# A change to a kernel

A Trainium2 kernel in Tile for eight cores. Each change is traced through the code before it is run; then its result is given, and at the end why.

## The inputs

From the reference program:

~~~python
kernel_name = 'mk_flamingo_gated_d1_seqx_r4_1e13eb'
~~~

The reference program's inputs, by name, type and shape, before any split over the cores:

~~~text
x: bfloat16 [2, 1024, 256]
ctx_1024: bfloat16 [2, 77, 256]
g_xattn: bfloat16 [1]
g_ffn: bfloat16 [1]
L0_xattn_Wq: bfloat16 [256, 512]
L0_xattn_Wk: bfloat16 [256, 512]
L0_xattn_Wv: bfloat16 [256, 512]
L0_xattn_Wo: bfloat16 [512, 256]
L0_xattn_bo: bfloat16 [256]
L0_ffn_w1: bfloat16 [1024, 256]
L0_ffn_b1: bfloat16 [1024]
L0_ffn_w2: bfloat16 [256, 1024]
L0_ffn_b2: bfloat16 [256]
~~~

## The kernel

This version passes the check below.

~~~python
from concourse import bass, mybir
from concourse.libnrt import PhysicalAddress, get_dma_mask_from_physical, logical_to_physical_core_id
BF = mybir.dt.bfloat16
F16 = mybir.dt.float16
F32 = mybir.dt.float32
ALU = mybir.AluOpType
ACT = mybir.ActivationFunctionType
AX = mybir.AxisListType
ENG = mybir.EngineType
GROUPS = [list(range(8))]
MAGIC = 12582912.0
EPS = 1e-5
N_ENG = 8
def input_shard_spec():
    return {
        "x": ("core_a", ("core_b", "hbm"), None),
        "ctx_1024": ("core_a", None, None),
        "L0_ffn_w1": (("core_a", "core_b", "hbm"), None),
        "L0_ffn_w2": (None, ("core_a", "core_b", "hbm")),
    }
def route_to_first(arm):
    rank = arm.logical % 8
    me = logical_to_physical_core_id(arm.logical % 128, arm.node_id_4 & 1, trn_type="TRN2")
    first = logical_to_physical_core_id((arm.logical - rank) % 128, arm.node_id_4 & 1, trn_type="TRN2")
    free = get_dma_mask_from_physical(me, first)
    engines = [e for e in range(16) if free >> e & 1][:N_ENG]
    assert len(engines) == N_ENG
    to = PhysicalAddress.from_phys(first)
    assert to.rid == arm.pa.rid
    return rank, to.pnc, arm.pa.rid, sum(1 << e for e in engines)
def kernel(tc, ins, outs):
    nc = tc.nc
    out = outs[0]
    x, ctx = ins["x"], ins["ctx_1024"]
    wq, wk, wv, wo = (ins["L0_xattn_" + n] for n in ("Wq", "Wk", "Wv", "Wo"))
    bo, w1, b1, w2, b2 = (ins[n] for n in ("L0_xattn_bo", "L0_ffn_w1", "L0_ffn_b1", "L0_ffn_w2", "L0_ffn_b2"))
    gx, gf = ins["g_xattn"], ins["g_ffn"]
    M, MP = 77, 80
    with (
        tc.tile_pool(name="sb", bufs=1) as sb,
        tc.tile_pool(name="ps", bufs=1, space=bass.MemoryType.PSUM) as ps,
    ):
        def T(shape, dt, name):
            return sb.tile(shape, dt, name=name)
        def B(bank, shape, dt, name):
            return ps.tile(shape, dt, name=name, tag=f"b{bank}")
        x_sb = T([128, 2, 256], BF, "x_sb")
        ctx_sb = T([MP, 256], BF, "ctx_sb")
        wq_sb, wk_sb, wv_sb = (T([128, 2, 512], BF, n) for n in ("wq_sb", "wk_sb", "wv_sb"))
        wo_sb = T([128, 4, 256], BF, "wo_sb")
        w1_sb = T([128, 256], BF, "w1_sb")
        w2_sb = T([128, 2, 128], BF, "w2_sb")
        g_sb = T([128, 2], BF, "g_sb")
        b1_sb = T([8, 128], BF, "b1_sb")
        bo_sb = T([1, 256], BF, "bo_sb")
        b2_sb = T([1, 256], BF, "b2_sb")
        nc.sync.dma_start(out=x_sb[:], in_=x[0].rearrange("(p t) d -> p t d", t=2))
        nc.scalar.dma_start(out=ctx_sb[0:M], in_=ctx[0])
        nc.sync.dma_start(out=wk_sb[:], in_=wk.rearrange("(k p) i -> p k i", p=128))
        nc.scalar.dma_start(out=ctx_sb[M:MP], in_=ctx[0, 0:MP - M])
        nc.sync.dma_start(out=wq_sb[:], in_=wq.rearrange("(k p) i -> p k i", p=128))
        nc.scalar.dma_start(out=w1_sb[:], in_=w1[:, :])
        nc.sync.dma_start(out=w2_sb[:], in_=w2.rearrange("(t p) h -> p t h", p=128))
        nc.scalar.preload_act_table_set("natural_log_exp_and_others")
        nc.sync.dma_start(out=wv_sb[:], in_=wv.rearrange("(k p) i -> p k i", p=128))
        nc.sync.dma_start(out=wo_sb[:], in_=wo.rearrange("(k p) d -> p k d", p=128))
        nc.sync.dma_start(out=b1_sb[:], in_=b1.rearrange("(r f) -> r f", r=8))
        nc.sync.dma_start(out=g_sb[:, 0:1], in_=gx[None, :].broadcast_to([128, 1]))
        nc.sync.dma_start(out=g_sb[:, 1:2], in_=gf[None, :].broadcast_to([128, 1]))
        nc.sync.dma_start(out=bo_sb[:], in_=bo[None, :])
        nc.sync.dma_start(out=b2_sb[:], in_=b2[None, :])
        ident = T([128, 128], BF, "ident")
        nc.gpsimd.memset(ident[:], 0.0)
        nc.gpsimd.affine_select(out=ident[:], in_=ident[:], pattern=[[-1, 128]], compare_op=ALU.not_equal, fill=1.0, base=0, channel_multiplier=1)
        onesb = T([128, 128], BF, "onesb")
        one16 = T([128, 1], F16, "one16")
        neg12 = T([128, 128], F16, "neg12")
        n8192 = T([128, 128], BF, "n8192")
        eps_t = T([128, 1], F32, "eps_t")
        eps2_t = T([128, 1], F32, "eps2_t")
        kb = T([128, 4, 5, 32], BF, "kb")
        vb = T([128, 4, 5, 32], BF, "vb")
        bog = T([128, 256], BF, "bog")
        b2c = T([128, 256], BF, "b2c")
        nc.vector.memset(onesb[:], 1.0)
        nc.vector.memset(eps_t[:], EPS)
        nc.vector.memset(eps2_t[:], EPS / 256.0)
        nc.vector.memset(kb[:], 0.0)
        nc.vector.memset(one16[:], 1.0)
        nc.vector.memset(neg12[:], -12.0)
        nc.vector.memset(vb[:], 0.0)
        nc.vector.memset(n8192[:], -8192.0)
        negi = T([128, 128], BF, "negi")
        nc.gpsimd.memset(negi[:], 0.0)
        nc.gpsimd.affine_select(out=negi[:], in_=negi[:], pattern=[[-1, 128]], compare_op=ALU.not_equal, fill=-1.0, base=0, channel_multiplier=1)
        ident16 = T([128, 128], F16, "ident16")
        nc.gpsimd.tensor_copy(ident16[:], ident[:])
        same = T([128, 8, 16], BF, "same")
        nc.gpsimd.affine_select(out=same[:], in_=onesb[:].rearrange("p (h j) -> p h j", h=8), pattern=[[-16, 8], [0, 16]], compare_op=ALU.is_ge, fill=0.0, base=0, channel_multiplier=1)
        nc.gpsimd.affine_select(out=same[:], in_=same[:], pattern=[[16, 8], [0, 16]], compare_op=ALU.is_ge, fill=0.0, base=15, channel_multiplier=-1)
        same4 = T([128, 8, 16], BF, "same4")
        nc.gpsimd.affine_select(out=same4[:], in_=same[:], pattern=[[16, 8], [0, 16]], compare_op=ALU.is_ge, fill=0.0, base=M - 65, channel_multiplier=-1)
        nc.gpsimd.memset(bog[:], 0.0)
        nc.gpsimd.memset(b2c[:], 0.0)
        wall = T([128, 8, 512], BF, "wall")
        yall = [T([128, 8, 256], BF, f"yall{t}") for t in range(2)]
        mine = T([128, 512], BF, "mine")
        y_sb = [T([128, 256], BF, f"y_sb{t}") for t in range(2)]
        xn = [T([128, 256], BF, f"xn{t}") for t in range(2)]
        xnT = [T([128, 2, 128], BF, f"xnT{t}") for t in range(2)]
        qT = [T([128, 4, 128], BF, f"qT{t}") for t in range(2)]
        ctxT = T([128, 2, MP], BF, "ctxT")
        vw = T([128, 5, 256], BF, "vw")
        w1T = wall[:, :, 0:256].rearrange("p r (k o) -> p r k o", k=2)
        w2T = wall[:, :, 256:512]
        st = T([128, 2, 6], F32, "st")
        mv = T([128, 2, 2], F32, "mv")
        rs1 = T([128, 2], F32, "rs1")
        mx = [T([128, 8], BF, f"mx{t}") for t in range(2)]
        mxb = [T([128, 128], BF, f"mxb{t}") for t in range(2)]
        e = [T([128, 5, 128], BF, f"e{t}") for t in range(2)]
        pT = [T([128, 5, 128], BF, f"pT{t}") for t in range(2)]
        rl = [T([128, 128], F32, f"rl{t}") for t in range(2)]
        rr = [T([128, 128], BF, f"rr{t}") for t in range(2)]
        x2c = [T([128, 256], F32, f"x2c{t}") for t in range(2)]
        xq = [T([128, 256], F16, f"xq{t}") for t in range(2)]
        xqT = [T([128, 2, 128], BF, f"xqT{t}") for t in range(2)]
        hr = [T([128, 512], BF, f"hr{t}") for t in range(2)]
        hq = [T([128, 8, 128], BF, f"hq{t}") for t in range(2)]
        mm = nc.tensor.matmul
        with (
            tc.collective(replica_groups=GROUPS, shared_outs=[wall[:], yall[0][:], yall[1][:]], sems=3) as cc,
            tc.manual_schedule(engines={ENG.PE, ENG.DVE, ENG.Activation}),
        ):
            def filler(bank, name):
                w = B(bank, [128, 512], F32, name)
                def fill(n, cols=128):
                    rhs = onesb[:].unsqueeze(1).broadcast_to([128, cols // 128, 128])
                    for _ in range(n):
                        mm(w[:, 0:cols], onesb[:], rhs, start=True, stop=True)
                return fill
            fill = filler(7, "warmA")
            fill(5, 512)
            nc.vector.bn_stats(st[:, 0, :], x_sb[:, 0, :])
            nc.vector.bn_aggr(mv[:, 0, :], st[:, 0, :])
            nc.vector.bn_stats(st[:, 1, :], x_sb[:, 1, :])
            nc.vector.bn_aggr(mv[:, 1, :], st[:, 1, :])
            ctxT_ps = B(1, [128, 2, MP], BF, "ctxT_ps")
            for k in range(2):
                nc.tensor.transpose(ctxT_ps[:, k, :], ctx_sb[:, k * 128:(k + 1) * 128], ident[0:MP, 0:MP])
            fill(8)
            nc.scalar.copy(ctxT[:], ctxT_ps[:])
            for t in range(2):
                nc.scalar.activation(rs1[:, t:t + 1], mv[:, t, 1:2], ACT.Ln, bias=eps_t[:])
                nc.scalar.activation(rs1[:, t:t + 1], rs1[:, t:t + 1], ACT.Exp, scale=-0.5)
                nc.vector.tensor_scalar(xn[t][:], x_sb[:, t, :], mv[:, t, 0:1], rs1[:, t:t + 1], ALU.subtract, ALU.mult)
            kT_ps = B(0, [128, 4, 5, 16], F32, "kT_ps")
            for m in range(4):
                for k in range(2):
                    mm(kT_ps[:, m], wk_sb[:, k, m * 128:(m + 1) * 128], ctxT[:, k, :], start=k == 0, stop=k == 1)
            xnT_ps = [None, None]
            for t in range(2):
                xnT_ps[t] = B(2 + t, [128, 2, 128], BF, f"xnT_ps{t}")
                for k in range(2):
                    nc.tensor.transpose(xnT_ps[t][:, k, :], xn[t][:, k * 128:(k + 1) * 128], ident[:])
                fill(4)
            nc.scalar.copy(xnT[0][:], xnT_ps[0][:])
            nc.vector.tensor_copy(xnT[1][:], xnT_ps[1][:])
            nc.scalar.copy(kb[64:128, :, :, 16:32], kT_ps[64:128])
            nc.vector.tensor_copy(kb[0:64, :, :, 0:16], kT_ps[0:64])
            for t in range(2):
                for half in range(2):
                    q_ps = B(4 + 2 * t + half, [128, 2, 128], F32, f"q_ps{t}{half}")
                    for i in range(2):
                        m = 2 * half + i
                        for k in range(2):
                            mm(q_ps[:, i, :], wq_sb[:, k, m * 128:(m + 1) * 128], xnT[t][:, k], start=k == 0, stop=k == 1)
                    if half == 0:
                        nc.scalar.mul(qT[t][:, 0:2, :], q_ps[:], 0.125)
                    else:
                        nc.vector.tensor_scalar(qT[t][:, 2:4, :], q_ps[:], 0.125, None, ALU.mult)
            fill = filler(7, "warmB")
            s_bank = ((1, 2), (3, 0))
            s_ps = [[None, None], [None, None]]
            sT_ps = [B(4, [128, 4, 128], F32, "sT_ps0"), B(6, [128, 4, 128], F32, "sT_ps1")]
            sT4_ps = B(5, [128, 2, 128], F32, "sT4_ps")
            def sT(t, c):
                return sT_ps[t][:, c, :] if c < 4 else sT4_ps[:, t, :]
            def scores(t):
                for half in range(2):
                    s_ps[t][half] = B(s_bank[t][half], [128, 2, 5, 2, 16], F32, f"s_ps{t}{half}")
                    for i in range(2):
                        mm(s_ps[t][half][:, i], qT[t][:, 2 * half + i, :], kb[:, 2 * half + i].rearrange("p c z -> p (c z)"), start=True, stop=True)
            def scores_T(t):
                for c in range(5):
                    for m in range(4):
                        mm(sT(t, c)[32 * m:32 * m + 32], kb[:, m, c, :], qT[t][:, m, :], start=c in (0, 4), stop=False)
            def maxima(t):
                for half in range(2):
                    nc.vector.tensor_reduce(
                        mx[t][:, 4 * half:4 * half + 4].rearrange("p (m s) -> p m s", m=2),
                        s_ps[t][half][:].rearrange("p m c s j -> p m s c j"), axis=AX.XY, op=ALU.max)
                nc.vector.tensor_copy(mxb[t][:].rearrange("p (h j) -> p h j", h=8), mx[t][:].unsqueeze(2).broadcast_to([128, 8, 16]))
            def less_max(t):
                for c in range(5):
                    mm(sT(t, c), mxb[t][:], negi[:], start=False, stop=c >= 3)
            def exps(t):
                nc.scalar.activation(e[t][:, 0:4, :], sT_ps[t][:], ACT.Exp)
                nc.scalar.activation(e[t][:, 4, :], sT4_ps[:, t, :], ACT.Exp)
            def sums(t, bank):
                sm_ps = B(bank, [128, 128], F32, f"sm_ps{t}")
                for c in range(5):
                    mm(sm_ps[:], (same if c < 4 else same4)[:].rearrange("p h j -> p (h j)"), e[t][:, c, :], start=c == 0, stop=c == 4)
                nc.scalar.activation(rl[t][:], sm_ps[:], ACT.Ln)
                nc.scalar.activation(rr[t][:], rl[t][:], ACT.Exp, scale=-1.0)
            def normalise(t):
                nc.vector.tensor_tensor(pT[t][:], e[t][:], rr[t][:].unsqueeze(1).broadcast_to([128, 5, 128]), ALU.mult)
            scores(0)
            scores_T(0)
            maxima(0)
            scores(1)
            wa = T([128, 512], BF, "wa")
            wr = T([128, 512], F16, "wr")
            nc.vector.tensor_scalar(wa[:, 0:256], w1_sb[:], 64.0, 127.0, ALU.mult, ALU.min)
            nc.vector.tensor_scalar(wa[:, 256:512], w2_sb[:].rearrange("p t h -> p (t h)"), 64.0, 127.0, ALU.mult, ALU.min)
            nc.vector.tensor_scalar(wr[:], wa[:], -128.0, 1536.0, ALU.max, ALU.add)
            fill(4)
            less_max(0)
            exps(0)
            scores_T(1)
            maxima(1)
            wT_ps = B(1, [128, 512], F32, "wT_ps")
            mm(wT_ps[:], neg12[:], one16[:].broadcast_to([128, 512]), start=True, stop=False)
            for k in range(4):
                mm(wT_ps[:, k * 128:(k + 1) * 128], wr[:, k * 128:(k + 1) * 128], ident16[:], start=False, stop=k == 3)
            b1_ps = B(2, [128, 8], F32, "b1_ps")
            mm(b1_ps[:], b1_sb[:], ident[0:8, 0:8], start=True, stop=True)
            sums(0, 3)
            nc.scalar.copy(mine[:], wT_ps[:])
            inc = cc.remote_dma_broadcast_einops(wall[:], mine[:], remote_sem=cc.sems[0], repeat="R p f -> S p R f")
            cc.wait_inc(cc.sems[0], inc, acquire=[wall[:]])
            less_max(1)
            exps(1)
            vT_ps = B(0, [128, 4, 5, 16], F32, "vT_ps")
            for m in range(4):
                for k in range(2):
                    mm(vT_ps[:, m], wv_sb[:, k, m * 128:(m + 1) * 128], ctxT[:, k, :], start=k == 0, stop=k == 1)
            nc.vector.tensor_copy(vb[0:64, :, 0:4, 0:16], vT_ps[0:64, :, 0:4])
            nc.vector.tensor_copy(vb[0:64, :, 4, 0:M - 64], vT_ps[0:64, :, 4, 0:M - 64])
            tg = T([128, 2], F32, "tg")
            nc.scalar.activation(tg[:], g_sb[:], ACT.Exp, scale=2.0)
            nc.vector.tensor_scalar(tg[:], tg[:], 1.0, None, ALU.add)
            nc.vector.reciprocal(tg[:], tg[:])
            nc.vector.tensor_scalar(tg[:], tg[:], -2.0, 1.0, ALU.mult, ALU.add)
            sf = T([128, 1], F32, "sf")
            nc.vector.tensor_scalar(bog[0:1, :], bo_sb[:], tg[0:1, 0:1], None, ALU.mult)
            nc.vector.tensor_scalar(sf[:], tg[:, 1:2], 1.0 / 65536.0, None, ALU.mult)
            normalise(0)
            nc.scalar.copy(vb[64:128, :, 0:4, 16:32], vT_ps[64:128, :, 0:4])
            nc.scalar.copy(vb[64:128, :, 4, 16:M - 48], vT_ps[64:128, :, 4, 0:M - 64])
            b1a = T([128, 8], F32, "b1a")
            b1c = T([128, 8], F16, "b1c")
            b2a = T([1, 256], BF, "b2a")
            b2r = T([1, 256], F16, "b2r")
            nc.vector.tensor_scalar(b1a[:], b1_ps[:], 64.0, 127.0, ALU.mult, ALU.min)
            nc.vector.tensor_scalar(b2a[:], b2_sb[:], 64.0, 127.0, ALU.mult, ALU.min)
            nc.vector.tensor_scalar(b1a[:], b1a[:], -128.0, MAGIC, ALU.max, ALU.add)
            nc.vector.tensor_scalar(b2r[:], b2a[:], -128.0, 1536.0, ALU.max, ALU.add)
            nc.vector.tensor_scalar(b1a[:], b1a[:], MAGIC, 16.0, ALU.subtract, ALU.mult)
            nc.vector.tensor_scalar(b2c[0:1, :], b2r[:], 1536.0, 1024.0, ALU.subtract, ALU.mult)
            nc.vector.tensor_scalar(b1c[:], b1a[:], 8192.0, None, ALU.add)
            vw_bank = (1, 2, 3)
            for g in range(3):
                cs = range(2 * g, min(2 * g + 2, 5))
                vw_ps = B(vw_bank[g], [128, 2, 256], F32, f"vw_ps{g}")
                for i, c in enumerate(cs):
                    for m in range(4):
                        mm(vw_ps[32 * m:32 * m + 32, i, :], vb[:, m, c, :], wo_sb[:, m, :], start=i == 0, stop=c == cs[-1])
                n = len(cs)
                nc.scalar.mul(vw[:, 2 * g:2 * g + n, :], vw_ps[:, 0:n, :], tg[:, 0:1])
                if g == 0:
                    sums(1, 0)
                    normalise(1)
            x2_ps = [B(4, [128, 256], F32, "x2_ps0"), B(6, [128, 256], F32, "x2_ps1")]
            st2 = [T([128, 6], F32, f"st2{t}") for t in range(2)]
            mv2 = [T([128, 2], F32, f"mv2{t}") for t in range(2)]
            rs2 = [T([128, 1], F32, f"rs2{t}") for t in range(2)]
            xc = [T([128, 256], F32, f"xc{t}") for t in range(2)]
            xqT_ps = [None, None]
            def x2(t):
                mm(x2_ps[t][:], ident[:], x_sb[:, t, :], start=True, stop=False)
                mm(x2_ps[t][:], onesb[:], bog[:], start=False, stop=False)
                for c in range(5):
                    mm(x2_ps[t][:], pT[t][:, c, :], vw[:, c, :], start=False, stop=c == 4)
            def ln2(t):
                nc.vector.bn_stats(st2[t][:], x2_ps[t][:])
                nc.vector.bn_aggr(mv2[t][:], st2[t][:])
                nc.scalar.activation(rs2[t][:], mv2[t][:, 1:2], ACT.Ln, bias=eps2_t[:], scale=1.0 / 256.0)
                nc.scalar.activation(rs2[t][:], rs2[t][:], ACT.Exp, scale=-0.5)
                nc.vector.tensor_scalar(xc[t][:], x2_ps[t][:], mv2[t][:, 0:1], None, ALU.subtract)
                nc.scalar.copy(x2c[t][:], x2_ps[t][:])
            def quant(t):
                nc.vector.tensor_scalar(xq[t][:], xc[t][:], rs2[t][:], 1536.0, ALU.mult, ALU.add)
            def xqT_mm(t):
                xqT_ps[t] = B(2 + t, [128, 2, 128], F32, f"xqT_ps{t}")
                mm(xqT_ps[t][:].rearrange("p k r -> p (k r)"), neg12[:], one16[:].broadcast_to([128, 256]), start=True, stop=False)
                for k in range(2):
                    mm(xqT_ps[t][:, k, :], xq[t][:, k * 128:(k + 1) * 128], ident16[:], start=False, stop=k == 1)
            def xqT_ev(t):
                nc.vector.tensor_scalar(xqT[t][:], xqT_ps[t][:], -128.0, 127.0, ALU.max, ALU.min)
            h_bank = ((0, 5), (1, 2))
            h_ps = [[None, None], [None, None]]
            def bias1(t):
                for b in range(2):
                    h_ps[t][b] = B(h_bank[t][b], [128, 4, 128], F32, f"h_ps{t}{b}")
                    mm(h_ps[t][b][:], ident16[:], b1c[:, 4 * b:4 * b + 4].unsqueeze(2).broadcast_to([128, 4, 128]), start=True, stop=False)
            def ffn1(t):
                for b in range(2):
                    for i in range(4):
                        for k in range(2):
                            mm(h_ps[t][b][:, i, :], w1T[:, 4 * b + i, k, :], xqT[t][:, k, :], start=False, stop=i == 3 and k == 1)
            def relu(t):
                nc.scalar.copy(hr[t][:], h_ps[t][0][:].rearrange("p r n -> p (r n)"))
                nc.vector.tensor_scalar(hq[t][:, 4:8, :], h_ps[t][1][:], 8192.0, 16320.0, ALU.max, ALU.min)
                nc.vector.tensor_scalar(hq[t][:, 0:4, :].rearrange("p r n -> p (r n)"), hr[t][:], 8192.0, 16320.0, ALU.max, ALU.min)
            y_ps = [None, None]
            def ffn2(t):
                y_ps[t] = B((4, 6)[t], [128, 256], F32, f"y_ps{t}")
                for i, r in enumerate((4, 5, 6, 7, 0, 1, 2, 3)):
                    mm(y_ps[t][:], hq[t][:, r, :], w2T[:, r, :], start=i == 0, stop=i == 7)
            def y_out(t):
                nc.vector.scalar_tensor_tensor(y_sb[t][:], y_ps[t][:], sf[:], x2c[t][:], ALU.mult, ALU.add)
            x2(0)
            ln2(0)
            bias1(0)
            quant(0)
            x2(1)
            cr_ps = B(1, [128, 256], F32, "cr_ps")
            mm(cr_ps[:], onesb[:], b2c[:], start=True, stop=False)
            for r in range(8):
                mm(cr_ps[:], n8192[:], w2T[:, r, :], start=False, stop=r == 7)
            crs = T([128, 256], F32, "crs")
            xqT_mm(0)
            xqT_ev(0)
            nc.scalar.mul(crs[:], cr_ps[:], sf[:])
            nc.gpsimd.tensor_tensor(x2c[0][:], x2c[0][:], crs[:], ALU.add)
            ln2(1)
            nc.gpsimd.tensor_tensor(x2c[1][:], x2c[1][:], crs[:], ALU.add)
            fill(4)
            ffn1(0)
            quant(1)
            xqT_mm(1)
            relu(0)
            xqT_ev(1)
            bias1(1)
            ffn1(1)
            ffn2(0)
            relu(1)
            y_out(0)
            ffn2(1)
            y_out(1)
            outv = out[:, :, :].rearrange("b n d -> (b n) d").rearrange("(r p t) d -> t p r d", r=8, t=2)
            for t in range(2):
                for arm in tc.SwitchCoreId([ENG.Pool, ENG.SP], n=512):
                    rank, pnc, rid, mask = route_to_first(arm)
                    if rank:
                        cc.remote_dma(yall[t][:, rank, :], y_sb[t][:], remote_sem=cc.sems[1 + t], pid=pnc, routing_id=rid, dma_engine_mask=mask)
                    else:
                        nc.sync.dma_start(out=outv[t, :, 0, :], in_=y_sb[t][:])
                        cc.wait_inc(cc.sems[1 + t], 7 * N_ENG, acquire=[yall[t][:]])
                        nc.sync.dma_start(out=outv[t, :, 1:8, :], in_=yall[t][:, 1:8, :])
~~~

## The check

Each version is built for the chip and then run in the instruction-level simulator with its race detector on. The run must end, and the outputs must be finite and agree with the reference within bounds. A version can fail by a data race, a semaphore race, a deadlock, NaN or inf, wrong values, a read of memory that it has not written, or a refusal by the build. The simulator fills memory that was never written with NaN and refuses most reads of bytes that still belong to an earlier tile. Tile gives a tile its slot at its first write; tiles of one tag take their slots in the order in which the code first writes them, while other ready work may be reordered; a deadlock over slots is found when the kernel is built.

## Change 1, to the kernel above

~~~diff
--- before.py
+++ after.py
@@ -45,7 +45,7 @@
         def B(bank, shape, dt, name):
             return ps.tile(shape, dt, name=name, tag=f"b{bank}")
         x_sb = T([128, 2, 256], BF, "x_sb")
-        ctx_sb = T([MP, 256], BF, "ctx_sb")
+        ctx_sb = T([M, 256], BF, "ctx_sb")
         wq_sb, wk_sb, wv_sb = (T([128, 2, 512], BF, n) for n in ("wq_sb", "wk_sb", "wv_sb"))
         wo_sb = T([128, 4, 256], BF, "wo_sb")
         w1_sb = T([128, 256], BF, "w1_sb")
@@ -55,18 +55,17 @@
         bo_sb = T([1, 256], BF, "bo_sb")
         b2_sb = T([1, 256], BF, "b2_sb")
         nc.sync.dma_start(out=x_sb[:], in_=x[0].rearrange("(p t) d -> p t d", t=2))
-        nc.scalar.dma_start(out=ctx_sb[0:M], in_=ctx[0])
+        nc.scalar.dma_start(out=ctx_sb[:], in_=ctx[0])
         nc.sync.dma_start(out=wk_sb[:], in_=wk.rearrange("(k p) i -> p k i", p=128))
-        nc.scalar.dma_start(out=ctx_sb[M:MP], in_=ctx[0, 0:MP - M])
+        nc.scalar.preload_act_table_set("natural_log_exp_and_others")
         nc.sync.dma_start(out=wq_sb[:], in_=wq.rearrange("(k p) i -> p k i", p=128))
-        nc.scalar.dma_start(out=w1_sb[:], in_=w1[:, :])
+        nc.sync.dma_start(out=w1_sb[:], in_=w1[:, :])
         nc.sync.dma_start(out=w2_sb[:], in_=w2.rearrange("(t p) h -> p t h", p=128))
-        nc.scalar.preload_act_table_set("natural_log_exp_and_others")
         nc.sync.dma_start(out=wv_sb[:], in_=wv.rearrange("(k p) i -> p k i", p=128))
         nc.sync.dma_start(out=wo_sb[:], in_=wo.rearrange("(k p) d -> p k d", p=128))
+        nc.scalar.dma_start(out=g_sb[:, 0:1], in_=gx[None, :].broadcast_to([128, 1]))
+        nc.scalar.dma_start(out=g_sb[:, 1:2], in_=gf[None, :].broadcast_to([128, 1]))
         nc.sync.dma_start(out=b1_sb[:], in_=b1.rearrange("(r f) -> r f", r=8))
-        nc.sync.dma_start(out=g_sb[:, 0:1], in_=gx[None, :].broadcast_to([128, 1]))
-        nc.sync.dma_start(out=g_sb[:, 1:2], in_=gf[None, :].broadcast_to([128, 1]))
         nc.sync.dma_start(out=bo_sb[:], in_=bo[None, :])
         nc.sync.dma_start(out=b2_sb[:], in_=b2[None, :])
         ident = T([128, 128], BF, "ident")
@@ -147,9 +146,10 @@
             nc.vector.bn_aggr(mv[:, 1, :], st[:, 1, :])
             ctxT_ps = B(1, [128, 2, MP], BF, "ctxT_ps")
             for k in range(2):
-                nc.tensor.transpose(ctxT_ps[:, k, :], ctx_sb[:, k * 128:(k + 1) * 128], ident[0:MP, 0:MP])
-            fill(8)
-            nc.scalar.copy(ctxT[:], ctxT_ps[:])
+                nc.tensor.transpose(ctxT_ps[:, k, 0:M], ctx_sb[:, k * 128:(k + 1) * 128], ident[0:M, 0:M])
+            fill(9)
+            nc.scalar.copy(ctxT[:, :, 0:M], ctxT_ps[:, :, 0:M])
+            nc.scalar.copy(ctxT[:, :, M:MP], ctxT_ps[:, :, 0:MP - M])
             for t in range(2):
                 nc.scalar.activation(rs1[:, t:t + 1], mv[:, t, 1:2], ACT.Ln, bias=eps_t[:])
                 nc.scalar.activation(rs1[:, t:t + 1], rs1[:, t:t + 1], ACT.Exp, scale=-0.5)
@@ -163,10 +163,10 @@
                 xnT_ps[t] = B(2 + t, [128, 2, 128], BF, f"xnT_ps{t}")
                 for k in range(2):
                     nc.tensor.transpose(xnT_ps[t][:, k, :], xn[t][:, k * 128:(k + 1) * 128], ident[:])
-                fill(4)
+                fill(3)
             nc.scalar.copy(xnT[0][:], xnT_ps[0][:])
+            nc.scalar.copy(kb[64:128, :, :, 16:32], kT_ps[64:128])
             nc.vector.tensor_copy(xnT[1][:], xnT_ps[1][:])
-            nc.scalar.copy(kb[64:128, :, :, 16:32], kT_ps[64:128])
             nc.vector.tensor_copy(kb[0:64, :, :, 0:16], kT_ps[0:64])
             for t in range(2):
                 for half in range(2):
@@ -179,7 +179,11 @@
                         nc.scalar.mul(qT[t][:, 0:2, :], q_ps[:], 0.125)
                     else:
                         nc.vector.tensor_scalar(qT[t][:, 2:4, :], q_ps[:], 0.125, None, ALU.mult)
-            fill = filler(7, "warmB")
+            wT_ps = B(7, [128, 512], F32, "wT_ps")
+            def fill(n, cols=128):
+                rhs = onesb[:].unsqueeze(1).broadcast_to([128, cols // 128, 128])
+                for _ in range(n):
+                    mm(wT_ps[:, 0:cols], onesb[:], rhs, start=True, stop=True)
             s_bank = ((1, 2), (3, 0))
             s_ps = [[None, None], [None, None]]
             sT_ps = [B(4, [128, 4, 128], F32, "sT_ps0"), B(6, [128, 4, 128], F32, "sT_ps1")]
@@ -202,11 +206,11 @@
                         s_ps[t][half][:].rearrange("p m c s j -> p m s c j"), axis=AX.XY, op=ALU.max)
                 nc.vector.tensor_copy(mxb[t][:].rearrange("p (h j) -> p h j", h=8), mx[t][:].unsqueeze(2).broadcast_to([128, 8, 16]))
             def less_max(t):
-                for c in range(5):
+                for c in (4, 0, 1, 2, 3):
                     mm(sT(t, c), mxb[t][:], negi[:], start=False, stop=c >= 3)
             def exps(t):
+                nc.scalar.activation(e[t][:, 4, :], sT4_ps[:, t, :], ACT.Exp)
                 nc.scalar.activation(e[t][:, 0:4, :], sT_ps[t][:], ACT.Exp)
-                nc.scalar.activation(e[t][:, 4, :], sT4_ps[:, t, :], ACT.Exp)
             def sums(t, bank):
                 sm_ps = B(bank, [128, 128], F32, f"sm_ps{t}")
                 for c in range(5):
@@ -215,86 +219,92 @@
                 nc.scalar.activation(rr[t][:], rl[t][:], ACT.Exp, scale=-1.0)
             def normalise(t):
                 nc.vector.tensor_tensor(pT[t][:], e[t][:], rr[t][:].unsqueeze(1).broadcast_to([128, 5, 128]), ALU.mult)
-            scores(0)
-            scores_T(0)
-            maxima(0)
-            scores(1)
             wa = T([128, 512], BF, "wa")
             wr = T([128, 512], F16, "wr")
             nc.vector.tensor_scalar(wa[:, 0:256], w1_sb[:], 64.0, 127.0, ALU.mult, ALU.min)
             nc.vector.tensor_scalar(wa[:, 256:512], w2_sb[:].rearrange("p t h -> p (t h)"), 64.0, 127.0, ALU.mult, ALU.min)
             nc.vector.tensor_scalar(wr[:], wa[:], -128.0, 1536.0, ALU.max, ALU.add)
             fill(4)
+            scores(0)
+            scores_T(0)
+            maxima(0)
+            scores(1)
+            mm(wT_ps[:], neg12[:], one16[:].broadcast_to([128, 512]), start=True, stop=False)
+            for k in range(4):
+                mm(wT_ps[:, k * 128:(k + 1) * 128], wr[:, k * 128:(k + 1) * 128], ident16[:], start=False, stop=k == 3)
+            nc.scalar.copy(mine[:], wT_ps[:])
+            inc = cc.remote_dma_broadcast_einops(wall[:], mine[:], remote_sem=cc.sems[0], repeat="R p f -> S p R f")
+            cc.wait_inc(cc.sems[0], inc, acquire=[wall[:]])
+            tg = T([128, 2], F32, "tg")
+            sf = T([128, 1], F32, "sf")
+            nc.scalar.activation(tg[:], g_sb[:], ACT.Exp, scale=2.0)
             less_max(0)
             exps(0)
             scores_T(1)
             maxima(1)
-            wT_ps = B(1, [128, 512], F32, "wT_ps")
-            mm(wT_ps[:], neg12[:], one16[:].broadcast_to([128, 512]), start=True, stop=False)
-            for k in range(4):
-                mm(wT_ps[:, k * 128:(k + 1) * 128], wr[:, k * 128:(k + 1) * 128], ident16[:], start=False, stop=k == 3)
-            b1_ps = B(2, [128, 8], F32, "b1_ps")
+            b1_ps = B(1, [128, 8], F32, "b1_ps")
             mm(b1_ps[:], b1_sb[:], ident[0:8, 0:8], start=True, stop=True)
-            sums(0, 3)
-            nc.scalar.copy(mine[:], wT_ps[:])
-            inc = cc.remote_dma_broadcast_einops(wall[:], mine[:], remote_sem=cc.sems[0], repeat="R p f -> S p R f")
-            cc.wait_inc(cc.sems[0], inc, acquire=[wall[:]])
-            less_max(1)
-            exps(1)
-            vT_ps = B(0, [128, 4, 5, 16], F32, "vT_ps")
+            vT_ps = B(7, [128, 4, 5, 16], F32, "vT_ps")
             for m in range(4):
                 for k in range(2):
                     mm(vT_ps[:, m], wv_sb[:, k, m * 128:(m + 1) * 128], ctxT[:, k, :], start=k == 0, stop=k == 1)
+            vw_ps = [B(1 + g, [128, 2, 256], F32, f"vw_ps{g}") for g in range(3)]
+            def fill(n, cols=512):
+                rhs = onesb[:].unsqueeze(1).broadcast_to([128, cols // 128, 128])
+                for _ in range(n):
+                    mm(vw_ps[2][:].rearrange("p a b -> p (a b)")[:, 0:cols], onesb[:], rhs, start=True, stop=True)
+            less_max(1)
+            sums(0, 0)
+            exps(1)
+            nc.vector.tensor_scalar(tg[:], tg[:], 1.0, None, ALU.add)
             nc.vector.tensor_copy(vb[0:64, :, 0:4, 0:16], vT_ps[0:64, :, 0:4])
+            nc.vector.reciprocal(tg[:], tg[:])
             nc.vector.tensor_copy(vb[0:64, :, 4, 0:M - 64], vT_ps[0:64, :, 4, 0:M - 64])
-            tg = T([128, 2], F32, "tg")
-            nc.scalar.activation(tg[:], g_sb[:], ACT.Exp, scale=2.0)
-            nc.vector.tensor_scalar(tg[:], tg[:], 1.0, None, ALU.add)
-            nc.vector.reciprocal(tg[:], tg[:])
             nc.vector.tensor_scalar(tg[:], tg[:], -2.0, 1.0, ALU.mult, ALU.add)
-            sf = T([128, 1], F32, "sf")
-            nc.vector.tensor_scalar(bog[0:1, :], bo_sb[:], tg[0:1, 0:1], None, ALU.mult)
-            nc.vector.tensor_scalar(sf[:], tg[:, 1:2], 1.0 / 65536.0, None, ALU.mult)
-            normalise(0)
             nc.scalar.copy(vb[64:128, :, 0:4, 16:32], vT_ps[64:128, :, 0:4])
             nc.scalar.copy(vb[64:128, :, 4, 16:M - 48], vT_ps[64:128, :, 4, 0:M - 64])
+            normalise(0)
             b1a = T([128, 8], F32, "b1a")
             b1c = T([128, 8], F16, "b1c")
             b2a = T([1, 256], BF, "b2a")
             b2r = T([1, 256], F16, "b2r")
+            nc.vector.tensor_scalar(bog[0:1, :], bo_sb[:], tg[0:1, 0:1], None, ALU.mult)
             nc.vector.tensor_scalar(b1a[:], b1_ps[:], 64.0, 127.0, ALU.mult, ALU.min)
             nc.vector.tensor_scalar(b2a[:], b2_sb[:], 64.0, 127.0, ALU.mult, ALU.min)
             nc.vector.tensor_scalar(b1a[:], b1a[:], -128.0, MAGIC, ALU.max, ALU.add)
             nc.vector.tensor_scalar(b2r[:], b2a[:], -128.0, 1536.0, ALU.max, ALU.add)
             nc.vector.tensor_scalar(b1a[:], b1a[:], MAGIC, 16.0, ALU.subtract, ALU.mult)
+            def vw_group(g):
+                cs = range(2 * g, min(2 * g + 2, 5))
+                for i, c in enumerate(cs):
+                    for m in range(4):
+                        mm(vw_ps[g][32 * m:32 * m + 32, i, :], vb[:, m, c, :], wo_sb[:, m, :], start=i == 0, stop=c == cs[-1])
+                n = len(cs)
+                nc.scalar.mul(vw[:, 2 * g:2 * g + n, :], vw_ps[g][:, 0:n, :], tg[:, 0:1])
+            fill(3)
+            sums(1, 5)
+            normalise(1)
             nc.vector.tensor_scalar(b2c[0:1, :], b2r[:], 1536.0, 1024.0, ALU.subtract, ALU.mult)
             nc.vector.tensor_scalar(b1c[:], b1a[:], 8192.0, None, ALU.add)
-            vw_bank = (1, 2, 3)
+            nc.vector.tensor_scalar(sf[:], tg[:, 1:2], 1.0 / 65536.0, None, ALU.mult)
             for g in range(3):
-                cs = range(2 * g, min(2 * g + 2, 5))
-                vw_ps = B(vw_bank[g], [128, 2, 256], F32, f"vw_ps{g}")
-                for i, c in enumerate(cs):
-                    for m in range(4):
-                        mm(vw_ps[32 * m:32 * m + 32, i, :], vb[:, m, c, :], wo_sb[:, m, :], start=i == 0, stop=c == cs[-1])
-                n = len(cs)
-                nc.scalar.mul(vw[:, 2 * g:2 * g + n, :], vw_ps[:, 0:n, :], tg[:, 0:1])
-                if g == 0:
-                    sums(1, 0)
-                    normalise(1)
+                vw_group(g)
             x2_ps = [B(4, [128, 256], F32, "x2_ps0"), B(6, [128, 256], F32, "x2_ps1")]
             st2 = [T([128, 6], F32, f"st2{t}") for t in range(2)]
             mv2 = [T([128, 2], F32, f"mv2{t}") for t in range(2)]
             rs2 = [T([128, 1], F32, f"rs2{t}") for t in range(2)]
             xc = [T([128, 256], F32, f"xc{t}") for t in range(2)]
             xqT_ps = [None, None]
-            def x2(t):
+            def x2_base(t):
                 mm(x2_ps[t][:], ident[:], x_sb[:, t, :], start=True, stop=False)
                 mm(x2_ps[t][:], onesb[:], bog[:], start=False, stop=False)
+            def x2(t):
                 for c in range(5):
                     mm(x2_ps[t][:], pT[t][:, c, :], vw[:, c, :], start=False, stop=c == 4)
             def ln2(t):
-                nc.vector.bn_stats(st2[t][:], x2_ps[t][:])
-                nc.vector.bn_aggr(mv2[t][:], st2[t][:])
+                if t == 0:
+                    nc.vector.bn_stats(st2[t][:], x2_ps[t][:])
+                    nc.vector.bn_aggr(mv2[t][:], st2[t][:])
                 nc.scalar.activation(rs2[t][:], mv2[t][:, 1:2], ACT.Ln, bias=eps2_t[:], scale=1.0 / 256.0)
                 nc.scalar.activation(rs2[t][:], rs2[t][:], ACT.Exp, scale=-0.5)
                 nc.vector.tensor_scalar(xc[t][:], x2_ps[t][:], mv2[t][:, 0:1], None, ALU.subtract)
@@ -308,7 +318,7 @@
                     mm(xqT_ps[t][:, k, :], xq[t][:, k * 128:(k + 1) * 128], ident16[:], start=False, stop=k == 1)
             def xqT_ev(t):
                 nc.vector.tensor_scalar(xqT[t][:], xqT_ps[t][:], -128.0, 127.0, ALU.max, ALU.min)
-            h_bank = ((0, 5), (1, 2))
+            h_bank = ((0, 5), (1, 7))
             h_ps = [[None, None], [None, None]]
             def bias1(t):
                 for b in range(2):
@@ -330,33 +340,36 @@
                     mm(y_ps[t][:], hq[t][:, r, :], w2T[:, r, :], start=i == 0, stop=i == 7)
             def y_out(t):
                 nc.vector.scalar_tensor_tensor(y_sb[t][:], y_ps[t][:], sf[:], x2c[t][:], ALU.mult, ALU.add)
+            x2_base(0)
+            x2_base(1)
             x2(0)
             ln2(0)
+            x2(1)
             bias1(0)
-            quant(0)
-            x2(1)
-            cr_ps = B(1, [128, 256], F32, "cr_ps")
+            cr_ps = B(7, [128, 256], F32, "cr_ps")
             mm(cr_ps[:], onesb[:], b2c[:], start=True, stop=False)
             for r in range(8):
                 mm(cr_ps[:], n8192[:], w2T[:, r, :], start=False, stop=r == 7)
             crs = T([128, 256], F32, "crs")
+            quant(0)
             xqT_mm(0)
+            nc.vector.bn_stats(st2[1][:], x2_ps[1][:])
+            nc.vector.bn_aggr(mv2[1][:], st2[1][:])
             xqT_ev(0)
+            ln2(1)
             nc.scalar.mul(crs[:], cr_ps[:], sf[:])
             nc.gpsimd.tensor_tensor(x2c[0][:], x2c[0][:], crs[:], ALU.add)
-            ln2(1)
             nc.gpsimd.tensor_tensor(x2c[1][:], x2c[1][:], crs[:], ALU.add)
-            fill(4)
             ffn1(0)
             quant(1)
             xqT_mm(1)
-            relu(0)
             xqT_ev(1)
             bias1(1)
+            relu(0)
             ffn1(1)
             ffn2(0)
+            y_out(0)
             relu(1)
-            y_out(0)
             ffn2(1)
             y_out(1)
             outv = out[:, :, :].rearrange("b n d -> (b n) d").rearrange("(r p t) d -> t p r d", r=8, t=2)
~~~

### Trace

1. Hunks in order.
 - `ctx_sb` shrinks from 80 to 77 partitions and its pad DMA goes. The `w1` load moves to SP, the two `g_sb` loads move to the ScalarE queue, and the table preload moves earlier.
 - The context transposes write 77 columns of `ctxT_ps`. Two ScalarE copies fill `ctxT`.
 - Filler counts change, and the ScalarE `kb` copy moves up.
 - `wT_ps` moves from bank 1 to bank 7 and doubles as the filler target.
 - `less_max` and `exps` take chunk 4 first.
 - Weight quantisation moves before `scores(0)`; the `wT_ps` matmuls, the copy to `mine` and the broadcast move before `less_max(0)`. `b1_ps` goes from bank 2 to 1, `vT_ps` from 0 to 7, `sm_ps0` from 3 to 0, `sm_ps1` from 0 to 5. `vw_ps` becomes a list on banks 1 to 3, and a filler writes `vw_ps[2]`.
 - `x2` is split, `bn_stats` for t=1 is hoisted, `cr_ps` goes from bank 1 to 7, the second bank of `h_ps[1]` from 2 to 7, and the tail is reordered.

2. Context padding. Is anything in `ctxT[:, :, 77:80]` unwritten? `nc.scalar.copy(ctxT[:, :, M:MP], ctxT_ps[:, :, 0:MP - M])` takes columns 0 to 2 of both k blocks, which the transposes wrote. The removed DMA put context rows 0 to 2 in rows 77 to 79, so the values match the old ones. `ctxT` is complete for `kT_ps` and `vT_ps`.

3. Odd transpose count. The Trainium skill's PSUM page says a 2-byte transpose writes slots in pairs, and an odd count zeroes the half-word after the last element. Block k=0 starts at byte 0, so its spare slot is element 77. Block k=1 starts at byte 160, a multiple of 4, so its spare slot is flat element 157. Both lie inside the 160-element row, and neither is read: the copies read 0:77 and 0:3. The operands are `[77,128]` data with `ident[0:77, 0:77]` and a bf16 output, so they agree.

4. Loads. `wa` reads `w1_sb` and `w2_sb`, both still DMA-written. `tg` reads both columns of `g_sb`, both still loaded. Nothing depends on the issuing queue, because Tile places the waits.

5. Bank 7. First writes in code order: `warmA`, `q_ps11` (4+2+1), `wT_ps`, `vT_ps`, `cr_ps`, `h_ps[1][1]`.
 - `wT_ps` is first written by `fill(4)`, which must wait for the DVE evacuation of `q_ps11`; that precedes the `wa` operations on DVE.
 - Does filler data remain in `wT_ps`? `mm(wT_ps[:], neg12[:], ..., start=True, stop=False)` overwrites all 512 columns afterwards, and no `fill` comes between it and the copy.
 - `vT_ps` waits for `scalar.copy(mine...)`, which needs only earlier PE work.
 - `cr_ps` waits for the four `vb` copies. `h_ps[1][1]` waits for the `crs` multiply, checked in step 11.

6. Banks 0 and 1. Bank 0: `kT_ps`, `s_ps11`, `sm_ps0`, `h_ps00`. `sm_ps0` needs `maxima(1)` finished; `less_max(1)`, just before it on PE, already needs `mxb[1]`. Bank 1: `ctxT_ps`, `s_ps00`, `b1_ps`, `vw_ps0`, `h_ps10`. `b1_ps` follows `maxima(0)`. `vw_ps0` waits for the DVE read of `b1_ps`; that DVE line sits after `normalise(0)` and before `normalise(1)`, and `normalise(0)` needs only `sums(0)`, which PE issued earlier. No cycle.

7. Banks 2, 3, 5. Bank 2: `xnT_ps0`, `s_ps01`, `vw_ps1`, `xqT_ps0`. Bank 3: `xnT_ps1`, `s_ps10`, `vw_ps2`, `xqT_ps1`. The list of `B(1 + g, ...)` only makes the tiles; slots come at first write, so `vw_ps[2]` takes bank 3 at `fill(3)`, after `maxima(1)`. Its `stop=True` writes are replaced in columns 0:256 by `vw_group(2)` with `start=True` in each quadrant, and only `[:, 0:1, :]` is read. Bank 5: `q_ps01`, `sT4_ps`, `sm_ps1`, `h_ps01`. `sums(1, 5)` needs `e[1]`, hence both reads of `sT4_ps` by `exps`, so the wait adds no dependence.

8. Accumulation bits in bank 5. Does `start` for t=1, c=4 clear an open t=0 sum? By the PSUM page a start clears the bits of the whole bank in the quadrant, not the data. PE order is `less_max(0)` and then `scores_T(1)`, so the t=0 sum is complete; its data stays for the ScalarE read, and same-bank accesses of one tile are serialised. In the new order (4,0,1,2,3) all adds are `start=False` onto written columns, and stops fall on c=4 and c=3, the last for each bank. Banks 4 and 6 carry chunks 0 to 3 only.

9. Cross-engine order in the attention part. ACT: copy `mine`, `tg` exp, `exps(0)`, `sums(0)` Ln/Exp, `exps(1)`, `vb` copies, `sums(1)`, `vw` multiplies. PE: `wT`, `less_max(0)`, `scores_T(1)`, `b1`, `vT`, `less_max(1)`, `sums(0)`, `fill`, `sums(1)`, `vw`. DVE: `wa`/`wr`, `maxima(0)`, `maxima(1)`, `tg` and `vb`, `normalise(0)`, biases, `normalise(1)`. Each ACT wait points to a load or to PE or DVE work whose own waits are already earlier in the lists. `tg` is finished before `normalise(0)`, so `bog`, `sf` and `vw` read a complete value.

10. Broadcast. `mine` is written by the copy above the send, and `wall` has no local writer. `cc.wait_inc(cc.sems[0], inc, acquire=[wall[:]])` still stands before the first `w1T`/`w2T` reader, and sem 0 has the same single use. The `yall` sends on sems 1 and 2 are unchanged.

11. FFN part. Is `st2[1]`/`mv2[1]` produced before `ln2(1)`, whose statistics are now skipped for t=1? The hoisted `bn_stats(st2[1]...)` and `bn_aggr` sit before `xqT_ev(0)`, after `x2(1)`. ACT: `ln2(1)`, `crs`, then `hr[0]`. PE `bias1(1)` waits for `crs`, which needs `cr_ps` and `ln2(1)`, all before `ffn1(0)` on PE. Pool adds `crs` to `x2c[1]` after the `ln2(1)` copy, both operands in SBUF. `x2_base` opens banks 4 and 6 with `start=True`; nothing else writes those banks before `x2` closes them.

12. Tail. DVE: `quant(1)`, `xqT_ev(1)`, `relu(0)`, `y_out(0)`, `relu(1)`, `y_out(1)`. PE: `ffn1(0)`, `xqT_mm(1)`, `bias1(1)`, `ffn1(1)`, `ffn2(0)`, `ffn2(1)`. `y_out(0)` waits for `ffn2(0)`, which needs `relu(0)` and `ffn1(1)`, the latter needing `xqT_ev(1)` and `bias1(1)`. `relu(1)` after `y_out(0)` feeds only `ffn2(1)`. No cycle. The last `fill(4)` is gone, and nothing touches `vw_ps[2]` after bank 3 passes to `xqT_ps1`.

13. Weighing. No fault was followed to a failure. The riskiest new access is the filler into `wT_ps` and `vw_ps[2]`, tiles that later carry real data. It is closed by the `start=True` matmuls that overwrite every column later read. The odd transpose is second, closed by its unread spare slots. What remains is an unseen builder rule on the odd transpose. The forecast is that the version passes.

Verdict before the run: it passes the check (chance of passing: 87 in 100).

### Result

The version passed the check.

## Why change 1 passed

A near version read memory that it had not written, or went out of bounds:

~~~text
concourse.bass_interp.WorkerFailure: Worker process crashed during simulation: 1 (exit code 1), 2 (exit code 1), 3 (exit code 1), 4 (exit code 1), 5 (exit code 1), 6 (exit code 1), 7 (exit code 1), 8 (exit code 1)
Worker 1 raised RuntimeError: Attempt to read data for sbuf tensor xq0_194 (id: 64) accessed memory that's uninitialized
(The other workers' errors are in this exception's `raised`, and on stderr.)
~~~

From that version to this one:

~~~diff
--- before.py
+++ after.py
@@ -352,6 +352,6 @@
                 mm(cr_ps[:], n8192[:], w2T[:, r, :], start=False, stop=r == 7)
             crs = T([128, 256], F32, "crs")
+            quant(0)
             xqT_mm(0)
-            quant(0)
             nc.vector.bn_stats(st2[1][:], x2_ps[1][:])
             nc.vector.bn_aggr(mv2[1][:], st2[1][:])
~~~

`xqT_mm(0)` reads `xq[0]` as a matmul operand: `xq[t][:, k * 128:(k + 1) * 128]`. The only writer of that tile is `quant(0)`, the `tensor_scalar` into `xq[t][:]`. Change 1 moves `quant(0)` from before `x2(1)` to just before `xqT_mm(0)`, so one line keeps the read behind its write.

Tile derives its semaphores from the accesses already traced. A read traced after the write waits for it; a read traced before the write has no producer to wait for. The near version has `xqT_mm(0)` first and `quant(0)` second. Its run stopped with "sbuf tensor xq0_194 ... accessed memory that's uninitialized". That is `xq0`; the message names only the tensor, but its only readers in the code are the two `ident16` matmuls of `xqT_mm(0)`. The diff between the two versions is that swap alone.

The inputs of `quant(0)`, `xc[0]` and `rs2[0]`, come from `ln2(0)`, which still precedes it. The same kind of risk exists for t=1: `ln2(1)` no longer computes statistics, but the hoisted `bn_stats(st2[1][:], ...)` and `bn_aggr` stand before it, and `quant(1)` stays before `xqT_mm(1)`. The passing kernel before the change had `quant(0)` ahead of `x2(1)`, hence also ahead of the read.

The trace in hindsight. The forecast was right. Step 11 did the nearest work: it asked whether a moved producer, `bn_stats` for `mv2[1]`, still precedes its reader. It never put that question to `quant(0)`, which the same hunk moves to within one line of `xqT_mm(0)`; step 12 covers only `quant(1)`. Step 13 ranked the fillers and the odd transpose as riskiest, so the place the near version broke was left unclosed. The pass settles the doubt in step 13 about a builder rule on the 77-column transpose: the build and simulator accept it; on a chip it was not run.

To carry over. When a Tile edit reorders helper calls such as `quant(0)` and `xqT_mm(0)`, check for every moved call that each tile it writes is still written before the first call that reads it.
